# A change to a kernel

A Trainium2 kernel in Tile for eight cores. Each change is traced through the code before it is run; then its result is given, and at the end why.

## The inputs

From the reference program:

~~~python
kernel_name = 'mk_macaron_d1_jaxref_r8_72aaf0'
_drawn_inputs = setup_float32
def setup_float32(seed: int=0):
    np.random.seed(seed)
    _w = jnp.asarray
    def _L0_attn_setup():
        import jax, jax.numpy as jnp
        import numpy as np
        N_HEADS = 16
        ROPE_BASE = 10000.0
        def _rope(x):
            B, L, H, Dh = x.shape
            half = Dh // 2
            inv_freq = 1.0 / ROPE_BASE ** (jnp.arange(0, half, dtype=jnp.float32) / half)
            ang = jnp.arange(L, dtype=jnp.float32)[:, None] * inv_freq[None, :]
            cos = jnp.concatenate([jnp.cos(ang), jnp.cos(ang)], axis=-1).astype(x.dtype)
            sin = jnp.concatenate([jnp.sin(ang), jnp.sin(ang)], axis=-1).astype(x.dtype)
            cos = cos[None, :, None, :]
            sin = sin[None, :, None, :]
            x1, x2 = (x[..., :half], x[..., half:])
            rot = jnp.concatenate([-x2, x1], axis=-1)
            return x * cos + rot * sin
        key = jax.random.key(0)
        k1, k2, k3 = jax.random.split(key, 3)
        B, L, D = (2, 256, 128)
        x = jax.random.normal(k1, (B, L, D), dtype=jnp.float32)
        w_qkv = jax.random.normal(k2, (3 * D, D), dtype=jnp.float32) * D ** (-0.5)
        w_out = jax.random.normal(k3, (D, D), dtype=jnp.float32) * D ** (-0.5)
        return {'x': x, 'w_qkv': w_qkv, 'w_out': w_out}
    _L0_attn_in = _L0_attn_setup()
    def _L0_ffn_setup():
        import jax, jax.numpy as jnp
        import numpy as np
        B, S, D, E, F = (2, 256, 128, 14, 256)
        key = jax.random.key(0)
        k = jax.random.split(key, 4)
        h = jax.random.normal(k[0], (B, S, D), dtype=jnp.float32)
        router_w = jax.random.normal(k[1], (D, E), dtype=jnp.float32) * 0.02
        w1 = jax.random.uniform(k[2], (E, D, F), dtype=jnp.float32, minval=-1.0, maxval=1.0) * float(np.sqrt(6.0 / D))
        w2 = jax.random.uniform(k[3], (E, F, D), dtype=jnp.float32, minval=-1.0, maxval=1.0) * float(np.sqrt(6.0 / F))
        b1 = jnp.zeros((E, F), dtype=jnp.float32)
        b2 = jnp.zeros((E, D), dtype=jnp.float32)
        return {'h': h, 'router_w': router_w, 'w1': w1, 'b1': b1, 'w2': w2, 'b2': b2}
    _L0_ffn_in = _L0_ffn_setup()
    _d = {'L0_attn_x': _L0_attn_in['x'], 'L0_attn_w_qkv': _L0_attn_in['w_qkv'], 'L0_attn_w_out': _L0_attn_in['w_out'], 'L0_ffn_router_w': _L0_ffn_in['router_w'], 'L0_ffn_w1': _L0_ffn_in['w1'], 'L0_ffn_b1': _L0_ffn_in['b1'], 'L0_ffn_w2': _L0_ffn_in['w2'], 'L0_ffn_b2': _L0_ffn_in['b2']}
    _x0 = _d['L0_attn_x']
    _d['L0_attn_x'] = jax.random.normal(jax.random.fold_in(jax.random.key(0), 1), (4, 1024, 128), dtype=_x0.dtype)
    del _x0
    return _d
def setup_float32(seed=0):
    import zlib
    import numpy as np
    out = dict(_drawn_inputs(seed))
    spreads = {'L0_ffn_b1': (0.0, 0.711), 'L0_ffn_b2': (0.0, 0.684)}
    factors = {}
    for name, (base, spread) in spreads.items():
        noise = np.random.default_rng([zlib.crc32(name.encode()), seed]).standard_normal(out[name].shape)
        drawn = base * np.exp(spread * noise) if base else spread * noise
        out[name] = jnp.asarray(drawn.astype(out[name].dtype))
    for name, factor in factors.items():
        out[name] = (out[name] * factor).astype(out[name].dtype)
    return out
def setup_inputs():
    return {k: jnp.asarray(v).astype(jnp.bfloat16) for k, v in setup_float32(0).items()}
~~~

## The kernel

This version passes the check below.

~~~python
import numpy as np
import ml_dtypes
import concourse.tile as tile
from concourse import mybir
import concourse.bass as bass
from concourse.libnrt import (
    PhysicalAddress,
    get_dma_mask_from_physical,
    logical_to_physical_core_id,
)
BF = mybir.dt.bfloat16
F32 = mybir.dt.float32
U32 = mybir.dt.uint32
AF = mybir.ActivationFunctionType
OP = mybir.AluOpType
ENG = mybir.EngineType
NE = 14
SCALE = 8.0 ** -0.5
def input_shard_spec():
    return {"L0_attn_x": (("core_a", "core_b"), "hbm", None)}
def _tables():
    p = np.arange(128)
    d = p % 8
    inv = 1.0 / 10000.0 ** (np.arange(4, dtype=np.float32) / 4.0)
    ang = np.arange(1024, dtype=np.float32)[:, None] * inv[None, :].astype(np.float32)
    c, s = np.cos(ang), np.sin(ang)
    cos = c[:, d % 4].T
    sin = s[:, d % 4].T
    tab = np.zeros((2, 128, 1024), np.float32)
    for h in range(2):
        tab[h, :, :512] = cos[:, h * 512 : h * 512 + 512]
        tab[h, :, 512:] = sin[:, h * 512 : h * 512 + 512]
    cf = np.zeros((128, 160), np.float32)
    cf[:, :14] = np.arange(14)[None, :]
    for j in range(4):
        cf[:, 14 + j] = ((p % 32) // 8 == j).astype(np.float32)
    cf[:, 18:22] = -0.5
    cf[:, 22] = np.e
    cf[:, 32:160] = np.eye(128)
    cb = np.eye(128).astype(np.float32)
    sel = np.zeros((NE, NE, 128), np.float32)
    for e in range(NE):
        sel[e, e, :] = 1.0
    bf = ml_dtypes.bfloat16
    return tab.astype(bf), cf, cb.astype(bf), sel.astype(bf)
def kernel(tc, ins, outs):
    nc = tc.nc
    x_in, out = ins["L0_attn_x"], outs[0]
    tab_np, cf_np, cb_np, sel_np = _tables()
    tab_d = nc.inline_tensor(tab_np, name="rope_tab")
    cf_d = nc.inline_tensor(cf_np, name="const_f32")
    cb_d = nc.inline_tensor(cb_np, name="const_bf16")
    sel_d = nc.inline_tensor(sel_np, name="const_sel")
    pid = nc.sync.partition_id()
    with (
        tc.sbuf_pool(name="const", bufs=1) as cp,
        tc.sbuf_pool(name="work", bufs=2) as wp,
        tc.sbuf_pool(name="probs", bufs=6) as prp,
        tc.psum_pool(name="ps", bufs=1) as pp,
    ):
        x0 = cp.tile([128, 4, 128], BF, name="x0")
        nc.sync.dma_start(out=x0[:], in_=x_in[0].rearrange("(t p) d -> p t d", p=128))
        cf = cp.tile([128, 160], F32, name="cf")
        nc.scalar.dma_start(out=cf[:], in_=cf_d[:, :])
        cb = cp.tile([128, 128], BF, name="cb")
        nc.scalar.dma_start(out=cb[:], in_=cb_d[:, :])
        rw = cp.tile([128, NE], BF, name="rw")
        nc.scalar.dma_start(out=rw[:], in_=ins["L0_ffn_router_w"][:, :])
        sel = cp.tile([NE, NE, 128], BF, name="sel")
        nc.scalar.dma_start(out=sel[:], in_=sel_d[:, :, :])
        w1 = cp.tile([128, NE, 256], BF, name="w1")
        w1d = ins["L0_ffn_w1"][:, :, :].rearrange("e d f -> d e f")
        nc.sync.dma_start(out=w1[:, :7], in_=w1d[:, :7])
        nc.sync.dma_start(out=w1[:, 7:], in_=w1d[:, 7:])
        bias = cp.tile([NE, 384], BF, name="bias")
        nc.scalar.dma_start(out=bias[:, :256], in_=ins["L0_ffn_b1"][:, :])
        nc.scalar.dma_start(out=bias[:, 256:], in_=ins["L0_ffn_b2"][:, :])
        w2 = cp.tile([128, NE, 2, 128], BF, name="w2")
        w2d = ins["L0_ffn_w2"][:, :, :].rearrange("e (p c) d -> p e c d", c=2)
        nc.sync.dma_start(out=w2[:, :7], in_=w2d[:, :7])
        nc.sync.dma_start(out=w2[:, 7:], in_=w2d[:, 7:])
        wq = cp.tile([128, 4, 128], BF, name="wq")
        nc.scalar.dma_start(
            out=wq[:, :3], in_=ins["L0_attn_w_qkv"][:, :].rearrange("(c p) d -> p c d", p=128)
        )
        nc.scalar.dma_start(out=wq[:, 3], in_=ins["L0_attn_w_out"][:, :])
        tab = cp.tile([128, 1024], BF, name="tab")
        nc.sync.dma_start(
            out=tab[:], in_=tab_d[bass.ds(pid % 2, 1), :, :].rearrange("o p f -> p (o f)")
        )
        ident = cb[:]
        identf = cf[:, 32:160]
        iota = cf[:, :NE]
        neghalf = cf[:, 18:22]
        w1v = w1[:].rearrange("d e (f c) -> d e c f", c=2)
        b1v = bias[:, :256].rearrange("e (f c) -> e c f", c=2)
        b2v = bias[:, 256:]
        vaug = cp.tile([128, 8, 4, 4, 32], BF, name="vaug")
        vflat = vaug[:].rearrange("p k i (w jj) c -> p k (i w) jj c", jj=2)
        nc.vector.memset(vaug[:], 0.0)
        for jj in range(2):
            nc.vector.memset(vflat[:, :, :, jj, 16 * jj + 8 : 16 * jj + 9], 1.0)
        wT = cp.tile([128, 6, 128], BF, name="wT")
        def prep_weights():
            pw = pp.tile([128, 4, 128], BF, tag="o", name="pw")
            for c in range(4):
                nc.tensor.transpose(pw[:, c], wq[:, c], ident)
            nc.scalar.copy(wT[:, :4], pw[:])
            for c in range(2):
                src = wT[:, c].rearrange("p (h t u) -> p h t u", t=2, u=4)
                dst = wT[:, 4 + c].rearrange("p (h t u) -> p h t u", t=2, u=4)
                nc.gpsimd.tensor_scalar(dst[:, :, 0], src[:, :, 1], -1.0, 1.0, op0=OP.mult, op1=OP.mult)
                nc.gpsimd.tensor_copy(dst[:, :, 1], src[:, :, 0])
        def layernorm(xs, T):
            st = wp.tile([128, T, 6], F32, tag=f"st{T}", name="st")
            mv = wp.tile([128, T, 2], F32, tag=f"mv{T}", name="mv")
            for t in range(T):
                nc.vector.bn_stats(st[:, t], xs[:, t])
                nc.vector.bn_aggr(mv[:, t], st[:, t])
            ve = wp.tile([128, T], F32, tag=f"ve{T}", name="ve")
            nc.vector.tensor_scalar(ve[:], mv[:, :, 1], 1e-5, None, op0=OP.add)
            rs = wp.tile([128, T], F32, tag=f"rs{T}", name="rs")
            nc.gpsimd.tensor_tensor(rs[:], ve[:], neghalf[:, :T], op=OP.pow)
            h = wp.tile([128, T, 128], BF, tag=f"h{T}", name="h")
            for t in range(T):
                nc.vector.tensor_scalar(
                    h[:, t], xs[:, t], mv[:, t, 0:1], rs[:, t : t + 1], op0=OP.subtract, op1=OP.mult
                )
            return h
        def transposed(h, T, key):
            ps = pp.tile([128, T, 128], BF, tag="m", name="psT")
            for t in range(T):
                nc.tensor.transpose(ps[:, t], h[:, t], ident)
            hT = wp.tile([128, T * 128], BF, tag=f"hT{key}", name="hT")
            nc.vector.tensor_copy(hT[:], ps[:].rearrange("p t n -> p (t n)"))
            return hT
        def front(xs, T, use_act):
            n = T * 128
            h = layernorm(xs, T)
            yield
            hT = transposed(h, T, f"f{T}")
            lg = pp.tile([128, T, 16], F32, tag="m", name="lg")
            for t in range(T):
                nc.tensor.matmul(lg[:, t, :NE], hT[:, t * 128 : t * 128 + 128], rw[:], start=True, stop=True)
            ls = wp.tile([128, T, NE], F32, tag=f"ls{T}", name="ls")
            nc.vector.tensor_copy(ls[:], lg[:, :, :NE])
            yield
            mx = wp.tile([128, T, 8], F32, tag=f"mx{T}", name="mx")
            ix = wp.tile([128, T, 8], U32, tag=f"ix{T}", name="ix")
            oh = wp.tile([128, T, NE], BF, tag=f"oh{T}", name="oh")
            for t in range(T):
                nc.vector.max(mx[:, t], ls[:, t])
                nc.vector.max_index(ix[:, t], mx[:, t], ls[:, t])
            ixf = wp.tile([128, T], F32, tag=f"ixf{T}", name="ixf")
            nc.vector.tensor_copy(ixf[:], ix[:, :, 0])
            for t in range(T):
                nc.vector.tensor_scalar(oh[:, t], iota, ixf[:, t : t + 1], None, op0=OP.is_equal)
            po = pp.tile([NE, n], BF, tag="m", name="po")
            for t in range(T):
                nc.tensor.transpose(po[:, t * 128 : t * 128 + 128], oh[:, t], ident)
            ohT = wp.tile([NE, n], BF, tag=f"ohT{T}", name="ohT")
            nc.vector.tensor_copy(ohT[:], po[:])
            yield
            sh = wp.tile([128, T, NE], F32, tag=f"sh{T}", name="sh")
            nc.gpsimd.tensor_tensor(
                sh[:], ls[:], mx[:, :, 0:1].to_broadcast([128, T, NE]), op=OP.subtract
            )
            ex = wp.tile([128, T, NE], F32, tag=f"ex{T}", name="ex")
            if use_act:
                nc.scalar.activation(ex[:], sh[:], AF.Exp)
            else:
                nc.gpsimd.tensor_tensor(
                    ex[:], cf[:, 22:23].unsqueeze(1).to_broadcast([128, T, NE]), sh[:], op=OP.pow
                )
            return hT, ohT, ex
        def gate(ex, T):
            sm = wp.tile([128, T], F32, tag=f"sm{T}", name="sm")
            nc.vector.reduce_sum(sm[:], ex[:], axis=mybir.AxisListType.X)
            gw = wp.tile([128, T], F32, tag=f"gw{T}", name="gw")
            nc.vector.reciprocal(gw[:], sm[:])
            nc.vector.tensor_scalar(gw[:], gw[:], 0.5, None, op0=OP.mult)
            return gw
        def moe(xs, T, res, hT, ohT, gw_of, mode):
            n = T * 128
            M = wp.tile([128, NE, n], BF, tag=f"M{T}", name="M")
            xm = wp.tile([128, NE, n], BF, tag=f"xm{T}", name="xm")
            hid = pp.tile([128, 2, n], F32, tag="hid", name="hid")
            if mode == "dma":
                dr = tc.dram_tile([NE, n], BF)
                nc.sync.dma_start(out=dr[:, :], in_=ohT)
                nc.sync.dma_start(
                    out=M[:].rearrange("p e n -> p (e n)"),
                    in_=dr.rearrange("e n -> (e n)").unsqueeze(0).to_broadcast([128, NE * n]),
                )
                yield
            per = 1024 // n if mode == "pe" else 4
            for e0 in range(0, NE, per):
                es = range(e0, min(e0 + per, NE))
                ee = slice(e0, es[-1] + 1)
                hb = hT.unsqueeze(1).to_broadcast([128, len(es), n])
                if mode == "pe":
                    pm = pp.tile([128, per, n], F32, tag="S", name="pm", bufs=2)
                    for e in es:
                        nc.tensor.matmul(pm[:, e - e0], sel[:, e], ohT, start=True, stop=True)
                    nc.scalar.copy(M[:, ee], pm[:, : len(es)])
                nc.vector.tensor_tensor(xm[:, ee], M[:, ee], hb, op=OP.mult)
                for e in es:
                    for c in range(2):
                        nc.tensor.matmul(
                            hid[:, c], w1v[:, e, c], xm[:, e], start=(e == 0 and c == 0), stop=False,
                            skip_group_check=True,
                        )
                    if mode == "dma" and e % 2:
                        yield
            for c in range(2):
                nc.tensor.matmul(hid[:, c], b1v[:, c], ohT, start=False, stop=(c == 1), skip_group_check=True)
            yield
            g = wp.tile([128, 2, n], BF, tag=f"g{T}", name="g")
            nc.scalar.activation(g[:], hid[:], AF.Gelu)
            yield
            gm = wp.tile([128, NE, 2, n], BF, tag=f"gm{T}", name="gm")
            if T == 1:
                po2 = pp.tile([128, 128], F32, tag="o", name="po2")
            else:
                po2 = pp.tile([128, n], F32, tag="o", name="po2")
            for e0 in range(0, NE, 2):
                nc.vector.tensor_tensor(
                    gm[:, e0 : e0 + 2],
                    M[:, e0 : e0 + 2].unsqueeze(2).to_broadcast([128, 2, 2, n]),
                    g[:].unsqueeze(1).to_broadcast([128, 2, 2, n]),
                    op=OP.mult,
                )
                for e in (e0, e0 + 1):
                    for c in range(2):
                        first = e == 0 and c == 0
                        if T == 1:
                            nc.tensor.matmul(po2[:], gm[:, e, c], w2[:, e, c], start=first, stop=False)
                        else:
                            nc.tensor.matmul(po2[:], w2[:, e, c], gm[:, e, c], start=first, stop=False)
                yield
            if T == 1:
                nc.tensor.matmul(po2[:], ohT, b2v, start=False, stop=True)
                gw = gw_of()
                nc.vector.scalar_tensor_tensor(
                    res[:, 0], po2[:], gw[:, 0:1], xs[:, 0], op0=OP.mult, op1=OP.add
                )
                return
            nc.tensor.matmul(po2[:], b2v, ohT, start=False, stop=True)
            oT = wp.tile([128, n], BF, tag=f"oT{T}", name="oT")
            if mode == "pe":
                nc.scalar.copy(oT[:], po2[:])
            else:
                nc.vector.tensor_copy(oT[:], po2[:])
            pb = pp.tile([128, T, 128], BF, tag="m", name="pb")
            for t in range(T):
                nc.tensor.transpose(pb[:, t], oT[:, t * 128 : t * 128 + 128], ident)
            gw = gw_of()
            for t in range(T):
                nc.vector.scalar_tensor_tensor(
                    res[:, t], pb[:, t], gw[:, t : t + 1], xs[:, t], op0=OP.mult, op1=OP.add
                )
        def run(g):
            while True:
                try:
                    next(g)
                except StopIteration as s:
                    return s.value
        x1 = cp.tile([128, 4, 128], F32, name="x1")
        qm = cp.tile([128, 4, 512], BF, name="qm")
        kvo = [cp.tile([128, 512], BF, name=f"kvo{g}") for g in range(2)]
        kvr = [cp.tile([128, 512], BF, name=f"kvr{g}") for g in range(2)]
        def qkv(g):
            ts = slice(2 * g, 2 * g + 2)
            h2 = layernorm(x1[:, ts], 2)
            hT = transposed(h2, 2, "a")
            s = slice(g * 256, g * 256 + 256)
            cos, sin = tab[:, s], tab[:, 512 + g * 256 : 768 + g * 256]
            for c in (1, 0):
                pq = pp.tile([128, 2, 256], F32, tag="o" if c else "hid", name="pq")
                nc.tensor.matmul(pq[:, 0], wT[:, c], hT[:], start=True, stop=True)
                nc.tensor.matmul(pq[:, 1], wT[:, 4 + c], hT[:], start=True, stop=True)
                a = wp.tile([128, 256], F32, tag="ra", name="ra")
                b = wp.tile([128, 256], F32, tag="rb", name="rb")
                nc.vector.tensor_tensor(a[:], pq[:, 0], cos, op=OP.mult)
                nc.vector.tensor_tensor(b[:], pq[:, 1], sin, op=OP.mult)
                if c == 0:
                    q = wp.tile([128, 256], BF, tag="q", name="q")
                    nc.vector.tensor_tensor(q[:], a[:], b[:], op=OP.add)
                    for j in range(4):
                        nc.vector.tensor_scalar(
                            qm[:, j, s], q[:], cf[:, 14 + j : 15 + j], None, op0=OP.mult
                        )
                else:
                    nc.vector.tensor_tensor(kvo[g][:, :256], a[:], b[:], op=OP.add)
                    pv = pp.tile([128, 2, 128], F32, tag="m", name="pv")
                    for t in range(2):
                        nc.tensor.matmul(pv[:, t], hT[:, t * 128 : t * 128 + 128], wT[:, 2], start=True, stop=True)
                    nc.scalar.copy(kvo[g][:, 256:], pv[:].rearrange("p t d -> p (t d)"))
        def expand_v(src, slot):
            v = src[:, 256:].rearrange("p (t iw jj d) -> p t iw jj d", t=2, iw=8, jj=2)
            for jj in range(2):
                nc.gpsimd.tensor_copy(
                    vflat[:, 2 * slot : 2 * slot + 2, :, jj, 16 * jj : 16 * jj + 8], v[:, :, :, jj]
                )
        def phys(logical):
            return PhysicalAddress.from_phys(logical_to_physical_core_id(logical))
        def hop(arm, rank):
            base = arm.logical - arm.logical % 8
            dst = phys(base + rank)
            return dst, get_dma_mask_from_physical(arm.pa.phys, dst.phys)
        def exchange(g):
            with tc.collective(
                replica_groups=[list(range(8))], shared_outs=[kvr[g][:]], sems=1, stream=f"x{g}"
            ) as cc:
                (rs,) = cc.sems
                for arm in tc.SwitchCoreId([ENG.Pool], n=128):
                    dst, mask = hop(arm, arm.logical % 8 ^ 1)
                    cc.remote_dma(
                        kvr[g][:], kvo[g][:], remote_sem=rs, pid=dst.pnc, routing_id=dst.rid,
                        dma_engine_mask=mask,
                    )
                    cc.wait_inc(rs, mask.bit_count(), acquire=[kvr[g][:]])
        hT4, ohT4, ex4 = run(front(x0, 4, False))
        gws = []
        def gw4(g):
            if not gws:
                gws.append(gate(ex4, 4))
            return gws[0][:, 2 * g : 2 * g + 2]
        prep_weights()
        for g in range(2):
            s = slice(g * 256, g * 256 + 256)
            ts = slice(2 * g, 2 * g + 2)
            run(moe(x0[:, ts], 2, x1[:, ts], hT4[:, s], ohT4[:, s], lambda: gw4(g), "pe"))
            qkv(g)
            expand_v(kvo[g], 2 * g)
            exchange(g)
            expand_v(kvr[g], 2 * g + 1)
        x2 = cp.tile([128, 4, 128], F32, name="x2")
        xo = cp.tile([128, 4, 128], BF, name="xo")
        kts = []
        for g in range(2):
            for src in (kvo[g], kvr[g]):
                kts += [src[:, :128], src[:, 128:256]]
        def attend(t0, T):
            QB = T * 128
            nk = 512 // QB
            qs = slice(t0 * 128, t0 * 128 + QB)
            acc = pp.tile([128, 2, QB], F32, tag="acc", name="acc")
            first = [True] * 4
            pend = None
            def pv(pts, k0, j, last):
                for kk in range(nk):
                    for i in range(4):
                        r = slice(32 * i, 32 * i + 32)
                        nc.tensor.matmul(
                            acc[r, j // 2], vaug[:, k0 + kk, i, j], pts[i // 2][:, i % 2, kk],
                            start=first[i], stop=last and kk == nk - 1, skip_group_check=True,
                        )
                        first[i] = False
            for k0 in range(0, 8, nk):
                for j in range(4):
                    pts = []
                    for ih in range(2):
                        sp = pp.tile([128, 2, nk, QB], F32, tag="S", name="sp", bufs=2)
                        for kk in range(nk):
                            for i2 in range(2):
                                i = ih * 2 + i2
                                r = slice(32 * i, 32 * i + 32)
                                nc.tensor.matmul(
                                    sp[:, i2, kk], kts[k0 + kk][r], qm[r, j, qs], start=True, stop=True
                                )
                        pt = prp.tile([128, 2, nk, QB], BF, tag="pt", name="pt")
                        nc.scalar.activation(pt[:], sp[:], AF.Exp, scale=SCALE)
                        pts.append(pt)
                        if ih == 0 and pend:
                            pv(*pend, False)
                            pend = None
                        yield
                    pend = (pts, k0, j)
            pv(*pend, True)
            of = wp.tile([128, 2, QB], F32, tag=f"of{T}", name="of")
            nc.vector.tensor_copy(of[:], acc[:])
            yield
            for t in range(T):
                tt = t0 + t
                pt_ = pp.tile([128, 2, 128], F32, tag="m", name="ptT")
                for w in range(2):
                    nc.tensor.transpose(pt_[:, w], of[:, w, t * 128 : t * 128 + 128], identf)
                pt5 = pt_[:].rearrange("p w (i jj c) -> p w i jj c", i=4, jj=2)
                rc = wp.tile([128, 2, 8], F32, tag="rc", name="rc")
                nc.vector.reciprocal(rc[:], pt_[:].rearrange("p w (h c) -> p w h c", c=16)[:, :, :, 8])
                ot = wp.tile([128, 128], BF, tag="ot", name="ot")
                o5 = ot[:].rearrange("p (i w jj d) -> p i w jj d", i=4, w=2, jj=2)
                rc5 = rc[:].rearrange("p w (i jj) -> p w i jj", jj=2)
                for w in range(2):
                    nc.vector.tensor_tensor(
                        o5[:, :, w], pt5[:, w, :, :, :8],
                        rc5[:, w].unsqueeze(3).to_broadcast([128, 4, 2, 8]), op=OP.mult,
                    )
                pa = pp.tile([128, 128], BF, tag="m", name="pa")
                nc.tensor.transpose(pa[:], ot[:], ident)
                at = wp.tile([128, 128], BF, tag="at", name="at")
                nc.vector.tensor_copy(at[:], pa[:])
                pj = pp.tile([128, 128], F32, tag="m", name="pj")
                nc.tensor.matmul(pj[:], at[:], wT[:, 3], start=True, stop=True)
                nc.vector.tensor_tensor(x2[:, tt], pj[:], x1[:, tt], op=OP.add)
                yield
        def ffn2(t0, T, use_act, mode):
            ts = slice(t0, t0 + T)
            hT, ohT, ex = yield from front(x2[:, ts], T, use_act)
            yield
            yield from moe(x2[:, ts], T, xo[:, ts], hT[:], ohT[:], lambda: gate(ex, T), mode)
        def both(main, side):
            side = list(side)
            for _ in main:
                while side:
                    try:
                        next(side[0])
                        break
                    except StopIteration:
                        side.pop(0)
            return side
        run(attend(0, 2))
        rest = both(attend(2, 1), [ffn2(0, 2, True, "dma")])
        rest = both(attend(3, 1), rest + [ffn2(2, 1, True, "dma")])
        for g in rest:
            run(g)
        run(ffn2(3, 1, False, "pe"))
        allx = cp.tile([128, 8, 512], BF, name="allx")
        xof = xo[:].rearrange("p t d -> p (t d)")
        nc.gpsimd.tensor_copy(allx[:, 0], xof)
        with tc.collective(replica_groups=[list(range(8))], shared_outs=[allx[:]], sems=1, stream="gather") as cc:
            (rs,) = cc.sems
            base_masks = None
            for arm in tc.SwitchCoreId([ENG.Pool], n=128):
                rank = arm.logical % 8
                if rank != 0:
                    dst, mask = hop(arm, 0)
                    cc.remote_dma(
                        allx[:, rank], xof, remote_sem=rs, pid=dst.pnc, routing_id=dst.rid, dma_engine_mask=mask
                    )
                else:
                    cc.wait_entry_barrier(synchronizes=[])
                    base = arm.logical
                    tot = 0
                    for r in range(1, 8):
                        tot += get_dma_mask_from_physical(phys(base + r).phys, arm.pa.phys).bit_count()
                    cc.wait_inc(rs, tot, acquire=[allx[:]])
        outv = out[:, :, :].rearrange("b (h t p) d -> p (b h) t d", h=2, p=128)
        with tc.If(pid == 0):
            for r in range(8):
                nc.sync.dma_start(out=outv[:, r], in_=allx[:, r].rearrange("p (t d) -> p t d", t=4))
~~~

## The check

Each version is built for the chip and then run in the instruction-level simulator with its race detector on. The run must end, and the outputs must be finite and agree with the reference within bounds. A version can fail by a data race, a semaphore race, a deadlock, NaN or inf, wrong values, a read of memory that it has not written, or a refusal by the build. The simulator fills memory that was never written with NaN and refuses most reads of bytes that still belong to an earlier tile. Tile gives a tile its slot at its first write; tiles of one tag take their slots in the order in which the code first writes them, while other ready work may be reordered; a deadlock over slots is found when the kernel is built.

## Change 1, to the kernel above

~~~diff
--- before.py
+++ after.py
@@ -23,7 +23,9 @@
     d = p % 8
     inv = 1.0 / 10000.0 ** (np.arange(4, dtype=np.float32) / 4.0)
     ang = np.arange(1024, dtype=np.float32)[:, None] * inv[None, :].astype(np.float32)
-    c, s = np.cos(ang), np.sin(ang)
+    perm = (4 * np.arange(128)[None, :] + np.arange(4)[:, None]).reshape(-1)
+    perm = np.concatenate([perm, 512 + perm])
+    c, s = np.cos(ang)[perm], np.sin(ang)[perm]
     cos = c[:, d % 4].T
     sin = s[:, d % 4].T
     tab = np.zeros((2, 128, 1024), np.float32)
@@ -42,13 +44,13 @@
     for e in range(NE):
         sel[e, e, :] = 1.0
     bf = ml_dtypes.bfloat16
-    return tab.astype(bf), cf, cb.astype(bf), sel.astype(bf)
+    blob = np.concatenate([cf.view(bf), cb.astype(bf)], axis=1)
+    return tab.astype(bf), blob, sel.astype(bf)
 def kernel(tc, ins, outs):
     nc = tc.nc
     x_in, out = ins["L0_attn_x"], outs[0]
-    tab_np, cf_np, cb_np, sel_np = _tables()
+    tab_np, cb_np, sel_np = _tables()
     tab_d = nc.inline_tensor(tab_np, name="rope_tab")
-    cf_d = nc.inline_tensor(cf_np, name="const_f32")
     cb_d = nc.inline_tensor(cb_np, name="const_bf16")
     sel_d = nc.inline_tensor(sel_np, name="const_sel")
     pid = nc.sync.partition_id()
@@ -59,45 +61,49 @@
         tc.psum_pool(name="ps", bufs=1) as pp,
     ):
         x0 = cp.tile([128, 4, 128], BF, name="x0")
-        nc.sync.dma_start(out=x0[:], in_=x_in[0].rearrange("(t p) d -> p t d", p=128))
-        cf = cp.tile([128, 160], F32, name="cf")
-        nc.scalar.dma_start(out=cf[:], in_=cf_d[:, :])
-        cb = cp.tile([128, 128], BF, name="cb")
-        nc.scalar.dma_start(out=cb[:], in_=cb_d[:, :])
+        nc.sync.dma_start(out=x0[:], in_=x_in[0].rearrange("(p t) d -> p t d", t=4))
+        cblob = cp.tile([128, 448], BF, name="cblob")
+        nc.scalar.dma_start(out=cblob[:], in_=cb_d[:, :])
+        w1 = cp.tile([128, NE, 256], BF, name="w1")
+        nc.sync.dma_start(out=w1[:], in_=ins["L0_ffn_w1"][:, :, :].rearrange("e d f -> d e f"))
         rw = cp.tile([128, NE], BF, name="rw")
         nc.scalar.dma_start(out=rw[:], in_=ins["L0_ffn_router_w"][:, :])
         sel = cp.tile([NE, NE, 128], BF, name="sel")
         nc.scalar.dma_start(out=sel[:], in_=sel_d[:, :, :])
-        w1 = cp.tile([128, NE, 256], BF, name="w1")
-        w1d = ins["L0_ffn_w1"][:, :, :].rearrange("e d f -> d e f")
-        nc.sync.dma_start(out=w1[:, :7], in_=w1d[:, :7])
-        nc.sync.dma_start(out=w1[:, 7:], in_=w1d[:, 7:])
         bias = cp.tile([NE, 384], BF, name="bias")
-        nc.scalar.dma_start(out=bias[:, :256], in_=ins["L0_ffn_b1"][:, :])
-        nc.scalar.dma_start(out=bias[:, 256:], in_=ins["L0_ffn_b2"][:, :])
-        w2 = cp.tile([128, NE, 2, 128], BF, name="w2")
-        w2d = ins["L0_ffn_w2"][:, :, :].rearrange("e (p c) d -> p e c d", c=2)
-        nc.sync.dma_start(out=w2[:, :7], in_=w2d[:, :7])
-        nc.sync.dma_start(out=w2[:, 7:], in_=w2d[:, 7:])
+        nc.gpsimd.dma_start(out=bias[:, :256], in_=ins["L0_ffn_b1"][:, :])
+        nc.gpsimd.dma_start(out=bias[:, 256:], in_=ins["L0_ffn_b2"][:, :])
         wq = cp.tile([128, 4, 128], BF, name="wq")
         nc.scalar.dma_start(
             out=wq[:, :3], in_=ins["L0_attn_w_qkv"][:, :].rearrange("(c p) d -> p c d", p=128)
         )
         nc.scalar.dma_start(out=wq[:, 3], in_=ins["L0_attn_w_out"][:, :])
+        w2 = cp.tile([128, NE, 2, 128], BF, name="w2")
+        nc.sync.dma_start(
+            out=w2[:], in_=ins["L0_ffn_w2"][:, :, :].rearrange("e (p c) d -> p e c d", c=2)
+        )
         tab = cp.tile([128, 1024], BF, name="tab")
         nc.sync.dma_start(
             out=tab[:], in_=tab_d[bass.ds(pid % 2, 1), :, :].rearrange("o p f -> p (o f)")
         )
-        ident = cb[:]
+        cf = cblob[:, :320].bitcast(F32)
+        ident = cblob[:, 320:448]
         identf = cf[:, 32:160]
         iota = cf[:, :NE]
         neghalf = cf[:, 18:22]
         w1v = w1[:].rearrange("d e (f c) -> d e c f", c=2)
         b1v = bias[:, :256].rearrange("e (f c) -> e c f", c=2)
         b2v = bias[:, 256:]
+        warm = cp.tile([128, 512], BF, name="warm")
+        nc.vector.memset(warm[:], 0.0)
+        def keep_warm(k, tag="acc"):
+            for _ in range(k):
+                pz = pp.tile([128, 512], F32, tag=tag, name="pz")
+                nc.tensor.matmul(pz[:], warm[:, :128], warm[:], start=True, stop=True)
         vaug = cp.tile([128, 8, 4, 4, 32], BF, name="vaug")
         vflat = vaug[:].rearrange("p k i (w jj) c -> p k (i w) jj c", jj=2)
-        nc.vector.memset(vaug[:], 0.0)
+        nc.gpsimd.memset(vaug[:, :4], 0.0)
+        nc.vector.memset(vaug[:, 4:], 0.0)
         for jj in range(2):
             nc.vector.memset(vflat[:, :, :, jj, 16 * jj + 8 : 16 * jj + 9], 1.0)
         wT = cp.tile([128, 6, 128], BF, name="wT")
@@ -116,11 +122,13 @@
             mv = wp.tile([128, T, 2], F32, tag=f"mv{T}", name="mv")
             for t in range(T):
                 nc.vector.bn_stats(st[:, t], xs[:, t])
+            for t in range(T):
                 nc.vector.bn_aggr(mv[:, t], st[:, t])
             ve = wp.tile([128, T], F32, tag=f"ve{T}", name="ve")
             nc.vector.tensor_scalar(ve[:], mv[:, :, 1], 1e-5, None, op0=OP.add)
             rs = wp.tile([128, T], F32, tag=f"rs{T}", name="rs")
             nc.gpsimd.tensor_tensor(rs[:], ve[:], neghalf[:, :T], op=OP.pow)
+            yield
             h = wp.tile([128, T, 128], BF, tag=f"h{T}", name="h")
             for t in range(T):
                 nc.vector.tensor_scalar(
@@ -136,25 +144,27 @@
             return hT
         def front(xs, T, use_act):
             n = T * 128
-            h = layernorm(xs, T)
+            h = yield from layernorm(xs, T)
             yield
             hT = transposed(h, T, f"f{T}")
+            yield
             lg = pp.tile([128, T, 16], F32, tag="m", name="lg")
             for t in range(T):
                 nc.tensor.matmul(lg[:, t, :NE], hT[:, t * 128 : t * 128 + 128], rw[:], start=True, stop=True)
             ls = wp.tile([128, T, NE], F32, tag=f"ls{T}", name="ls")
             nc.vector.tensor_copy(ls[:], lg[:, :, :NE])
-            yield
             mx = wp.tile([128, T, 8], F32, tag=f"mx{T}", name="mx")
             ix = wp.tile([128, T, 8], U32, tag=f"ix{T}", name="ix")
             oh = wp.tile([128, T, NE], BF, tag=f"oh{T}", name="oh")
             for t in range(T):
                 nc.vector.max(mx[:, t], ls[:, t])
+            for t in range(T):
                 nc.vector.max_index(ix[:, t], mx[:, t], ls[:, t])
             ixf = wp.tile([128, T], F32, tag=f"ixf{T}", name="ixf")
             nc.vector.tensor_copy(ixf[:], ix[:, :, 0])
             for t in range(T):
                 nc.vector.tensor_scalar(oh[:, t], iota, ixf[:, t : t + 1], None, op0=OP.is_equal)
+            yield
             po = pp.tile([NE, n], BF, tag="m", name="po")
             for t in range(T):
                 nc.tensor.transpose(po[:, t * 128 : t * 128 + 128], oh[:, t], ident)
@@ -172,7 +182,7 @@
                 nc.gpsimd.tensor_tensor(
                     ex[:], cf[:, 22:23].unsqueeze(1).to_broadcast([128, T, NE]), sh[:], op=OP.pow
                 )
-            return hT, ohT, ex
+            return hT[:], ohT[:], ex
         def gate(ex, T):
             sm = wp.tile([128, T], F32, tag=f"sm{T}", name="sm")
             nc.vector.reduce_sum(sm[:], ex[:], axis=mybir.AxisListType.X)
@@ -180,81 +190,95 @@
             nc.vector.reciprocal(gw[:], sm[:])
             nc.vector.tensor_scalar(gw[:], gw[:], 0.5, None, op0=OP.mult)
             return gw
-        def moe(xs, T, res, hT, ohT, gw_of, mode):
+        def masks_by_dma(ohT, T):
             n = T * 128
             M = wp.tile([128, NE, n], BF, tag=f"M{T}", name="M")
+            dr = tc.dram_tile([NE, n], BF)
+            nc.sync.dma_start(out=dr[:, :], in_=ohT)
+            nc.sync.dma_start(
+                out=M[:].rearrange("p e n -> p (e n)"),
+                in_=dr.rearrange("e n -> (e n)").unsqueeze(0).to_broadcast([128, NE * n]),
+            )
+            return M
+        def moe_up(T, hT, ohT, M, hid_tag, per):
+            n = T * 128
             xm = wp.tile([128, NE, n], BF, tag=f"xm{T}", name="xm")
-            hid = pp.tile([128, 2, n], F32, tag="hid", name="hid")
-            if mode == "dma":
-                dr = tc.dram_tile([NE, n], BF)
-                nc.sync.dma_start(out=dr[:, :], in_=ohT)
-                nc.sync.dma_start(
-                    out=M[:].rearrange("p e n -> p (e n)"),
-                    in_=dr.rearrange("e n -> (e n)").unsqueeze(0).to_broadcast([128, NE * n]),
-                )
-                yield
-            per = 1024 // n if mode == "pe" else 4
-            for e0 in range(0, NE, per):
-                es = range(e0, min(e0 + per, NE))
-                ee = slice(e0, es[-1] + 1)
-                hb = hT.unsqueeze(1).to_broadcast([128, len(es), n])
-                if mode == "pe":
+            hid = pp.tile([128, 2, n], F32, tag=hid_tag, name="hid")
+            by_pe = M is None
+            if by_pe:
+                M = wp.tile([128, NE, n], BF, tag=f"M{T}", name="M")
+            chunks = [range(e0, min(e0 + per, NE)) for e0 in range(0, NE, per)]
+            def prepare(es):
+                ee = slice(es[0], es[-1] + 1)
+                if by_pe:
                     pm = pp.tile([128, per, n], F32, tag="S", name="pm", bufs=2)
                     for e in es:
-                        nc.tensor.matmul(pm[:, e - e0], sel[:, e], ohT, start=True, stop=True)
+                        nc.tensor.matmul(pm[:, e - es[0]], sel[:, e], ohT, start=True, stop=True)
                     nc.scalar.copy(M[:, ee], pm[:, : len(es)])
-                nc.vector.tensor_tensor(xm[:, ee], M[:, ee], hb, op=OP.mult)
+                nc.vector.tensor_tensor(
+                    xm[:, ee], M[:, ee], hT.unsqueeze(1).to_broadcast([128, len(es), n]), op=OP.mult
+                )
+            def up(es):
                 for e in es:
                     for c in range(2):
                         nc.tensor.matmul(
                             hid[:, c], w1v[:, e, c], xm[:, e], start=(e == 0 and c == 0), stop=False,
                             skip_group_check=True,
                         )
-                    if mode == "dma" and e % 2:
-                        yield
+            prepare(chunks[0])
+            for k in range(len(chunks)):
+                if k + 1 < len(chunks):
+                    prepare(chunks[k + 1])
+                up(chunks[k])
+                yield
             for c in range(2):
                 nc.tensor.matmul(hid[:, c], b1v[:, c], ohT, start=False, stop=(c == 1), skip_group_check=True)
-            yield
-            g = wp.tile([128, 2, n], BF, tag=f"g{T}", name="g")
+            return hid, M
+        def moe_gelu(hid, T):
+            g = wp.tile([128, 2, T * 128], BF, tag=f"g{T}", name="g")
             nc.scalar.activation(g[:], hid[:], AF.Gelu)
-            yield
+            return g
+        def moe_down(xs, T, res, ohT, ex, M, g, on_act):
+            n = T * 128
             gm = wp.tile([128, NE, 2, n], BF, tag=f"gm{T}", name="gm")
-            if T == 1:
-                po2 = pp.tile([128, 128], F32, tag="o", name="po2")
-            else:
-                po2 = pp.tile([128, n], F32, tag="o", name="po2")
-            for e0 in range(0, NE, 2):
+            po2 = pp.tile([128, n], F32, tag="o", name="po2")
+            step = 2 if T == 2 else 4
+            gw = None
+            for e0 in range(0, NE, step):
+                ne = min(step, NE - e0)
                 nc.vector.tensor_tensor(
-                    gm[:, e0 : e0 + 2],
-                    M[:, e0 : e0 + 2].unsqueeze(2).to_broadcast([128, 2, 2, n]),
-                    g[:].unsqueeze(1).to_broadcast([128, 2, 2, n]),
+                    gm[:, e0 : e0 + ne],
+                    M[:, e0 : e0 + ne].unsqueeze(2).to_broadcast([128, ne, 2, n]),
+                    g[:].unsqueeze(1).to_broadcast([128, ne, 2, n]),
                     op=OP.mult,
                 )
-                for e in (e0, e0 + 1):
+                for e in range(e0, e0 + ne):
                     for c in range(2):
                         first = e == 0 and c == 0
                         if T == 1:
                             nc.tensor.matmul(po2[:], gm[:, e, c], w2[:, e, c], start=first, stop=False)
                         else:
                             nc.tensor.matmul(po2[:], w2[:, e, c], gm[:, e, c], start=first, stop=False)
-                yield
+                if e0 + ne < NE:
+                    yield
+            gw = gate(ex, T)
             if T == 1:
                 nc.tensor.matmul(po2[:], ohT, b2v, start=False, stop=True)
-                gw = gw_of()
                 nc.vector.scalar_tensor_tensor(
                     res[:, 0], po2[:], gw[:, 0:1], xs[:, 0], op0=OP.mult, op1=OP.add
                 )
                 return
             nc.tensor.matmul(po2[:], b2v, ohT, start=False, stop=True)
+            yield
             oT = wp.tile([128, n], BF, tag=f"oT{T}", name="oT")
-            if mode == "pe":
+            if on_act:
                 nc.scalar.copy(oT[:], po2[:])
             else:
                 nc.vector.tensor_copy(oT[:], po2[:])
             pb = pp.tile([128, T, 128], BF, tag="m", name="pb")
             for t in range(T):
                 nc.tensor.transpose(pb[:, t], oT[:, t * 128 : t * 128 + 128], ident)
-            gw = gw_of()
+            yield
             for t in range(T):
                 nc.vector.scalar_tensor_tensor(
                     res[:, t], pb[:, t], gw[:, t : t + 1], xs[:, t], op0=OP.mult, op1=OP.add
@@ -271,12 +295,13 @@
         kvr = [cp.tile([128, 512], BF, name=f"kvr{g}") for g in range(2)]
         def qkv(g):
             ts = slice(2 * g, 2 * g + 2)
-            h2 = layernorm(x1[:, ts], 2)
+            h2 = yield from layernorm(x1[:, ts], 2)
             hT = transposed(h2, 2, "a")
+            yield
             s = slice(g * 256, g * 256 + 256)
             cos, sin = tab[:, s], tab[:, 512 + g * 256 : 768 + g * 256]
             for c in (1, 0):
-                pq = pp.tile([128, 2, 256], F32, tag="o" if c else "hid", name="pq")
+                pq = pp.tile([128, 2, 256], F32, tag="o", name="pq")
                 nc.tensor.matmul(pq[:, 0], wT[:, c], hT[:], start=True, stop=True)
                 nc.tensor.matmul(pq[:, 1], wT[:, 4 + c], hT[:], start=True, stop=True)
                 a = wp.tile([128, 256], F32, tag="ra", name="ra")
@@ -296,6 +321,7 @@
                     for t in range(2):
                         nc.tensor.matmul(pv[:, t], hT[:, t * 128 : t * 128 + 128], wT[:, 2], start=True, stop=True)
                     nc.scalar.copy(kvo[g][:, 256:], pv[:].rearrange("p t d -> p (t d)"))
+                    yield
         def expand_v(src, slot):
             v = src[:, 256:].rearrange("p (t iw jj d) -> p t iw jj d", t=2, iw=8, jj=2)
             for jj in range(2):
@@ -320,21 +346,64 @@
                         dma_engine_mask=mask,
                     )
                     cc.wait_inc(rs, mask.bit_count(), acquire=[kvr[g][:]])
-        hT4, ohT4, ex4 = run(front(x0, 4, False))
-        gws = []
-        def gw4(g):
-            if not gws:
-                gws.append(gate(ex4, 4))
-            return gws[0][:, 2 * g : 2 * g + 2]
+        def both(main, side):
+            side = list(side)
+            for _ in main:
+                for g in list(side):
+                    try:
+                        next(g)
+                    except StopIteration:
+                        side.remove(g)
+            return side
+        def alternate(*gens):
+            both(gens[0], gens[1:])
+            for g in gens[1:]:
+                run(g)
+        class Result:
+            def __init__(self, g):
+                self.g, self.v = g, None
+            def __iter__(self):
+                self.v = yield from self.g
+        order = tc.manual_schedule(engines={ENG.PE, ENG.Activation, ENG.DVE})
+        order.__enter__()
+        ts = [slice(0, 2), slice(2, 4)]
+        keep_warm(8)
+        fr = [Result(front(x0[:, ts[g]], 2, True)) for g in range(2)]
+        f0, f1 = (iter(f) for f in fr)
+        next(f0)
+        next(f1)
+        next(f0)
+        next(f0)
+        keep_warm(2)
+        next(f1)
+        next(f0)
+        next(f1)
+        keep_warm(2)
+        next(f0)
+        next(f1)
+        run(f0)
+        next(f1)
+        run(f1)
         prep_weights()
-        for g in range(2):
-            s = slice(g * 256, g * 256 + 256)
-            ts = slice(2 * g, 2 * g + 2)
-            run(moe(x0[:, ts], 2, x1[:, ts], hT4[:, s], ohT4[:, s], lambda: gw4(g), "pe"))
-            qkv(g)
+        hT0, ohT0, ex0 = fr[0].v
+        hT1, ohT1, ex1 = fr[1].v
+        M1 = masks_by_dma(ohT1, 2)
+        hid0, M0 = run(moe_up(2, hT0, ohT0, None, "hid", 4))
+        g0 = moe_gelu(hid0, 2)
+        u1 = Result(moe_up(2, hT1, ohT1, M1, "acc", 4))
+        d0 = moe_down(x0[:, ts[0]], 2, x1[:, ts[0]], ohT0, ex0, M0, g0, True)
+        alternate(d0, iter(u1))
+        hid1, _ = u1.v
+        g1 = moe_gelu(hid1, 2)
+        def send(g):
+            yield from qkv(g)
             expand_v(kvo[g], 2 * g)
             exchange(g)
             expand_v(kvr[g], 2 * g + 1)
+        def second():
+            yield from moe_down(x0[:, ts[1]], 2, x1[:, ts[1]], ohT1, ex1, M1, g1, False)
+            yield from send(1)
+        side = both(send(0), [second()])
         x2 = cp.tile([128, 4, 128], F32, name="x2")
         xo = cp.tile([128, 4, 128], BF, name="xo")
         kts = []
@@ -372,11 +441,12 @@
                         pt = prp.tile([128, 2, nk, QB], BF, tag="pt", name="pt")
                         nc.scalar.activation(pt[:], sp[:], AF.Exp, scale=SCALE)
                         pts.append(pt)
-                        if ih == 0 and pend:
-                            pv(*pend, False)
-                            pend = None
-                        yield
+                        if ih == 0:
+                            yield
+                    if pend:
+                        pv(*pend, False)
                     pend = (pts, k0, j)
+                    yield
             pv(*pend, True)
             of = wp.tile([128, 2, QB], F32, tag=f"of{T}", name="of")
             nc.vector.tensor_copy(of[:], acc[:])
@@ -405,28 +475,41 @@
                 nc.tensor.matmul(pj[:], at[:], wT[:, 3], start=True, stop=True)
                 nc.vector.tensor_tensor(x2[:, tt], pj[:], x1[:, tt], op=OP.add)
                 yield
-        def ffn2(t0, T, use_act, mode):
-            ts = slice(t0, t0 + T)
-            hT, ohT, ex = yield from front(x2[:, ts], T, use_act)
-            yield
-            yield from moe(x2[:, ts], T, xo[:, ts], hT[:], ohT[:], lambda: gate(ex, T), mode)
-        def both(main, side):
-            side = list(side)
-            for _ in main:
-                while side:
-                    try:
-                        next(side[0])
-                        break
-                    except StopIteration:
-                        side.pop(0)
-            return side
-        run(attend(0, 2))
-        rest = both(attend(2, 1), [ffn2(0, 2, True, "dma")])
-        rest = both(attend(3, 1), rest + [ffn2(2, 1, True, "dma")])
-        for g in rest:
+        def ffn2_up(t0, T):
+            hT, ohT, ex = yield from front(x2[:, t0 : t0 + T], T, True)
+            M = masks_by_dma(ohT, T)
+            for _ in range(6):
+                yield
+            hid, _ = yield from moe_up(T, hT, ohT, M, "hid", 2 * (3 - T))
+            yield
+            return hid, M, ohT, ex
+        def ffn2_down(t0, T, hid, M, ohT, ex):
+            g = moe_gelu(hid, T)
+            yield
+            s = slice(t0, t0 + T)
+            yield from moe_down(x2[:, s], T, xo[:, s], ohT, ex, M, g, False)
+        def ffn2(t0, T):
+            hid, M, ohT, ex = yield from ffn2_up(t0, T)
+            yield from ffn2_down(t0, T, hid, M, ohT, ex)
+        def last():
+            hT, ohT, ex = yield from front(x2[:, 3:4], 1, False)
+            hid, M = yield from moe_up(1, hT, ohT, None, "acc", 8)
+            g = moe_gelu(hid, 1)
+            yield
+            yield from moe_down(x2[:, 3:4], 1, xo[:, 3:4], ohT, ex, M, g, False)
+        def chain(*gens):
+            for g in gens:
+                yield from g
+        side = both(attend(0, 2), side)
+        side = both(attend(2, 1), side + [ffn2(0, 2)])
+        mid = Result(ffn2_up(2, 1))
+        side = both(attend(3, 1), side + [iter(mid)])
+        for g in side:
             run(g)
-        run(ffn2(3, 1, False, "pe"))
+        alternate(last(), ffn2_down(2, 1, *mid.v))
+        order.__exit__(None, None, None)
         allx = cp.tile([128, 8, 512], BF, name="allx")
+        nc.gpsimd.memset(allx[:, 1:], 0.0)
         xof = xo[:].rearrange("p t d -> p (t d)")
         nc.gpsimd.tensor_copy(allx[:, 0], xof)
         with tc.collective(replica_groups=[list(range(8))], shared_outs=[allx[:]], sems=1, stream="gather") as cc:
@@ -446,7 +529,6 @@
                     for r in range(1, 8):
                         tot += get_dma_mask_from_physical(phys(base + r).phys, arm.pa.phys).bit_count()
                     cc.wait_inc(rs, tot, acquire=[allx[:]])
-        outv = out[:, :, :].rearrange("b (h t p) d -> p (b h) t d", h=2, p=128)
-        with tc.If(pid == 0):
-            for r in range(8):
-                nc.sync.dma_start(out=outv[:, r], in_=allx[:, r].rearrange("p (t d) -> p t d", t=4))
+        outv = out[:, :, :].rearrange("b (h p t) d -> p (b h) (t d)", h=2, t=4)
+        for r in range(8):
+            [nc.sync, nc.scalar][r % 2].dma_start(out=outv[:, r], in_=allx[:, r])
~~~

### Trace

1. Hunks in order.
- `_tables`: rope rows permuted by `perm`; `cf` and `cb` packed into one bf16 blob [128, 448].
- Loads: `x0` becomes "(p t)"; `cblob` replaces `cf` and `cb`; `w1`, `w2` are one DMA each; `bias` moves to gpsimd.
- `keep_warm`: tile `pz` [128,512] F32, tag "acc". The `vaug` memset is split between gpsimd and vector.
- `layernorm`, `front`, `qkv` become generators with new yields.
- `moe` is split into `masks_by_dma`, `moe_up` (tag `hid_tag`), `moe_gelu`, `moe_down` (tag "o").
- `qkv`: both `pq` tiles use tag "o"; earlier the c=0 one used "hid".
- Driver: `tc.manual_schedule` over PE, Activation, DVE; `both`, `alternate`, `send`, `second`.
- `attend`: `pv` moves after the second half. `ffn2` is split, `last` is new.
- Tail: `allx[:, 1:]` memset; the `tc.If(pid == 0)` is removed; output layout "(h p t)".

2. Do rows, rope and output agree? Tile t, partition p holds row 4p+t. Column t*128+p of the table needs position 4p+t; `perm` flattens [4,128] to exactly that, and adds 512 for the second half. The output "(h p t) d -> p (b h) (t d)" undoes it. Key order in attention is irrelevant because each K tile is paired with its own V tile.

3. Is the blob sound? `cf` is [128,160] fp32, so its view is 320 bf16 columns; 320+128=448. `cblob[:, :320].bitcast(F32)` starts at byte 0 and `ident` at 640. Element alignment holds.

4. PSUM space: "S" 2 x 4096 B is 4 banks; "o", "m", "hid", "acc" are at most 2048 B, one bank each. That is 8 banks, exactly the eight the Trainium skill gives per partition. `pm` in `last` is 8*128*4 = 4096 B, which fits "S".

5. Accumulation. `hid[:, 0]` and `hid[:, 1]` share a bank, with `start` only at e=0, c=0. The Trainium skill's PSUM page says such a start clears the written bits of the bank, so the first c=1 matmul overwrites. In `attend`, `first[i]` is per quadrant of `acc`, so the same rule covers j//2 = 1.

6. "pt" slots: `pend` holds two tiles and the current `pts` two, out of six. The later `pv` fits.

7. Start-up. `f0` and `f1` share "m". Does any yield separate an "m" write from its reader? `psT` is copied inside `transposed`; `lg` is copied to `ls` before the next yield; `po` is copied to `ohT` before its yield. None does. `pz` has no reader and frees after its matmul.

8. `alternate(d0, iter(u1))`: `d0` holds `po2` in "o"; `u1` holds `hid` in "acc" and takes M by DMA, so it needs no "S". No tag is shared except the private "m" use in `d0`: `pb` is written, then `yield`, then read. `u1` allocates no "m". `d0` is exhausted before the next phase, so "o" is free again.

9. `both(send(0), [second()])`. Which tags meet? `send(0)` runs `qkv(0)`, whose `pq` is `tag="o"` for both c. `second` starts with `moe_down`, whose `po2` is `tag="o"`. The pool is `bufs=1`, and `pq` passes no bufs of its own: a single slot.
Trip by hand:
- Main, first part: `layernorm` stats of x1[:, 0:2], then its new `yield`.
- Side, first next: gm for e 0,1 and four matmuls into `po2`. This first write takes the "o" slot. `e0 + ne` = 2 < 14, so it yields.
- Main, second part: h, transposes into "m", copy to hT, `yield`.
- Side, second next: gm for e 2,3, four more matmuls into `po2`.
- Main, third part: c=1, `nc.tensor.matmul(pq[:, 0], wT[:, c], hT[:], ...)`, a first write to a new "o" tile.

10. Can `po2` be released by then? Its last reader is `nc.vector.tensor_copy(oT[:], po2[:])`, issued after the remaining chunks e0 = 4, 6, 8, 10, 12, the bias matmul and a yield. All of them come from later side steps. So `pq` waits for a copy that waits for PE matmuls written after `pq`.

11. Could those matmuls go ahead of `pq`? The region is opened with `tc.manual_schedule(engines={ENG.PE, ENG.Activation, ENG.DVE})`, which by its name and use keeps PE and DVE in written order; its body is not printed. On PE, `pq` precedes the `po2` matmuls for e ≥ 4. On DVE, `tensor_tensor(a[:], pq[:, 0], cos, ...)` precedes the gm product for e0=4. Both queues close the cycle: `pq` needs `po2` freed, `po2` needs e ≥ 4, and e ≥ 4 stands behind `pq` and its reader. The former kernel ran `moe` to its end before `qkv`, so the pair never met there.

12. A second count of the steps: do enough side steps come earlier to finish `moe_down`? It yields 6 times in the loop, once before `oT` and once before the residual, 8 in all. Only 2 side steps precede `pq`. The copy of `po2` happens on the 8th next. The overlap stands.

13. "m" has a related overlap in principle: `pb` in `moe_down` is read only after a yield, while `attend` uses "m" for `ptT`. During `attend(0, 2)` the side is in `moe_down` only for the first few yields, long before `ptT`; no meeting there.

14. `attend(0, 2)` reads `kts[4]` at k0=4, after 16 yields. `second` has 8+3 = 11 yields, 3 of them consumed during `send(0)`, so it ends at the 9th next; `kvo[1]` and `kvr[1]` are written first in code order.

15. `last` against `ffn2_down(2, 1)`: both use "o". The latter has 1+3 yields and ends while `last` is still in `front` (5 yields) or `moe_up`, so its `po2` is read before the other is written.

16. Tail. Every core now stores; ranks other than 0 read `allx[:, 1:]`, which the new gpsimd memset wrote. That memset precedes the collective naming `allx` in `shared_outs`. Whether `out` is private per core is not shown.

17. Weighing: values, space and initialisation hold where the lines show them. The "o" slot cycle of steps 9 to 12 does not depend on timing and should be met when the slots are allotted at build time, before anything runs. The remaining doubt is whether the manual order is strict. The forecast is a deadlock over slots.

Verdict before the run: it deadlocks (chance of passing: 12 in 100).

### Result

The version deadlocked.

~~~text
concourse.bass_interp.DeadlockException: Deadlock detected!
Tile pq_449 (needed by I-450, InstMatmult from kernel.py::305) is waiting for a slot of tag 'o' of pool 'ps' (bufs=1); all of that tag's slots are held by po2_430.
If the tiles on a line above must be live at the same time, raise bufs= for their tag or give some of them another tag.
Core 0, ins I-451, InstMatmult from kernel.py::306 deadlocked waiting for instruction I-450, InstMatmult from kernel.py::305 to start in instruction I-451
Core 0, ins I-454, InstTensorTensor from kernel.py::309 deadlocked waiting for instruction I-451, InstMatmult from kernel.py::306 to complete in instruction I-454
Core 0, ins I-454, InstTensorTensor from kernel.py::309 deadlocked waiting for instruction I-450, InstMatmult from kernel.py::305 to complete in instruction I-454
Core 0, ins I-455, InstTensorTensor from kernel.py::310 deadlocked waiting for instruction I-451, InstMatmult from kernel.py::306 to complete in instruction I-455
Core 0, ins I-455, InstTensorTensor from kernel.py::310 deadlocked waiting for instruction I-454, InstTensorTensor from kernel.py::309 to start in instruction I-455
Core 0, ins I-456, InstTensorTensor from kernel.py::319 deadlocked waiting for instruction I-455, InstTensorTensor from kernel.py::310 to complete in instruction I-456
Core 0, ins I-456, InstTensorTensor from kernel.py::319 deadlocked waiting for instruction I-454, InstTensorTensor from kernel.py::309 to complete in instruction I-456
Core 0, ins I-458, InstMatmult from kernel.py::322 deadlocked waiting for instruction I-451, InstMatmult from kernel.py::306 to start in instruction I-458
Core 0, ins I-459, InstMatmult from kernel.py::322 deadlocked waiting for instruction I-458, InstMatmult from kernel.py::322 to start in instruction I-459
Core 0, ins I-460, InstTensorCopy from kernel.py::323 deadlocked waiting for instruction I-459,
~~~

## Trying a fix

Steps 9 to 11 found it: `pq_449`, needed by I-450, waits for tag 'o', held by `po2_430`. Both `pq` tiles need a tag that `moe_down` never holds. "hid" fits: `hid0` was read by `moe_gelu`, `hid1` sits in "acc", and `attend` never uses "hid".

~~~diff
--- before.py
+++ after.py
@@ -302,5 +302,5 @@
             cos, sin = tab[:, s], tab[:, 512 + g * 256 : 768 + g * 256]
             for c in (1, 0):
-                pq = pp.tile([128, 2, 256], F32, tag="o", name="pq")
+                pq = pp.tile([128, 2, 256], F32, tag="hid", name="pq")
                 nc.tensor.matmul(pq[:, 0], wT[:, c], hT[:], start=True, stop=True)
                 nc.tensor.matmul(pq[:, 1], wT[:, 4 + c], hT[:], start=True, stop=True)
~~~

Each `pq` is read by `a` and `b` before any yield, so one "hid" slot serves both values of c, and `po2` drains alone in "o". `pq` is 2048 B, as `hid` is, so PSUM stays at eight banks. The later `hid` of `ffn2` is written after `send(1)` ends. The deadlock hid the tail: the memset of `allx[:, 1:]` against peers' writes, and stores to `out` from every core, remain the main risk. Chance of passing: 80 in 100.

The patched version passed the check.

The patched version passes in the simulator, which bears out the forecast, tail included; it was not run on a chip. The patch cures the fault: `pq` and `po2` no longer share a slot, and the interleaving of `send(0)` with `second()` stays. It gives up no overlap of the change. The two `pq` tiles still take turns in one slot, as they did in "o".

## Why change 1 failed

A one-slot tag cannot serve two tiles when the first one's release is ordered behind the second's first write. The rule comes from the code's `bufs=1` pool and from the waits in the message; the written order inside `tc.manual_schedule` closes the cycle. In the starting kernel `run(moe(...))` finished before `qkv(g)`, which protected the shared tag.

On a chip. The build stops while the instructions are being ordered, so no program exists and nothing reaches a chip.

The trace in hindsight. The forecast of a deadlock over slots was right. Steps 9 to 12 decided it, and their counts hold. A detail of step 1 is false: `front` does not become a generator, since it already was one and only gains and moves yields; nothing rests on this. Step 11 rested on an unprinted body, "by its name and use keeps PE and DVE in written order". The message supports that reading for PE: I-458, a `pv` matmul into tag "m" that needs nothing from `pq`, waits for I-451 to start. Step 16 left open whether `out` is private per core; the patched version keeps that tail and passes. The "m" meeting of step 13 and the "o" meeting of step 15 were dismissed; the patched version keeps both places and passes.

To carry over. When sequential phases become interleaved generators under a fixed engine order, list for each tag the tiles not yet released at every yield. Where the other generator first-writes that tag while all its slots are held, check that nothing the release needs is queued behind that write or behind the readers of the new tile.
